# A change to a kernel

A Trainium2 kernel in raw Bass. Each change is traced through the code before it is run; then its result is given, and at the end why.

## The inputs

The reference program's inputs, by name, type and shape:

~~~text
x: float32 [4, 256, 256]
itok_BxS_13_99985: int32 [4, 256]
ctx_2048: float32 [4, 256, 256]
mask_1xSxS2_ff0: float32 [1, 256, 256]
L0_ffn_w1: float32 [1024, 256]
L0_ffn_w2: float32 [256, 1024]
L1_xattn_Wq: float32 [256, 2048]
L1_xattn_bq: float32 [2048]
L1_xattn_Wk: float32 [256, 512]
L1_xattn_bk: float32 [512]
L1_xattn_Wv: float32 [256, 512]
L1_xattn_bv: float32 [512]
L1_xattn_Wo: float32 [2048, 256]
L1_xattn_qn_w: float32 [128]
L1_xattn_kn_w: float32 [128]
L1_ffn_gate_w: float32 [256, 32]
L1_ffn_wg: float32 [32, 256, 96]
L1_ffn_wu: float32 [32, 256, 96]
L1_ffn_wd: float32 [32, 96, 256]
L1_ffn_sg: float32 [256, 192]
L1_ffn_su: float32 [256, 192]
L1_ffn_sd: float32 [192, 256]
~~~

## The kernel

This version passes the check below. Parts that the changes do not touch are left out, as marked.

~~~python
from contextlib import ExitStack
import concourse.bass as bass
from concourse import mybir
F32 = mybir.dt.float32
F32R = mybir.dt.float32r
BF16 = mybir.dt.bfloat16
I32 = mybir.dt.int32
ALU = mybir.AluOpType
ACT = mybir.ActivationFunctionType
AX = mybir.AxisListType
P = 128
MAGIC = 12582912.0
def build_program(nc, x, itok, ctx_in, mask_in, w1, w2, Wq, bq, Wk, bk, Wv, bv, Wo, qn_w, kn_w,
                  gate_w, wg, wu, wd, sg, su, sd, out):
    B, S, D = x.shape
    T = B * S
    NT = T // P
    ND = D // P
# ... lines 19 to 22 left out
    HD = qn_w.shape[0]
    NKV = Wk.shape[1] // HD
    NH = Wq.shape[1] // HD
    G = NH // NKV
    NE, _, FE = wg.shape
    FS = sg.shape[1]
    TOPK = 6
    HALF = T // 2
    NHALF = 2
    LN_EPS, Q_EPS, RMS_EPS = 1e-5, 1e-5, 1e-6
    with ExitStack() as ctx:
        stacks = [ctx]
        def sb(name, shape, dt=F32):
            return stacks[-1].enter_context(nc.sbuf_tensor(name, shape, dt))
        def sem(name):
            return ctx.enter_context(nc.semaphore(name))
        x_sb = sb("x_sb", [P, NT, D])
        xn = sb("xn", [P, NT, D])
        xT_h = sb("xT_h", [P, ND, T], F32R)
        xT_l = sb("xT_l", [P, ND, T], F32R)
        ctxT_h = sb("ctxT_h", [P, ND, T], F32R)
        ctxT_l = sb("ctxT_l", [P, ND, T], F32R)
        ident = sb("ident", [P, P])
# ... lines 46 to 55 left out
        bqT = sb("bqT", [P, NH])
# ... lines 57 to 61 left out
        ps = ctx.enter_context(nc.psum_tensor("ps", [P, 8, 512], F32))
# ... lines 63 to 65 left out
        wo_r = sb("wo_r", [P, G, D])
        wq_h = sb("wq_h", [P, ND, G * HD], F32R)
        wq_l = sb("wq_l", [P, ND, G * HD], F32R)
        wkv_h = sb("wkv_h", [P, ND, 2 * HD], F32R)
        wkv_l = sb("wkv_l", [P, ND, 2 * HD], F32R)
        wo_h = sb("wo_h", [P, G, D], F32R)
        wo_l = sb("wo_l", [P, G, D], F32R)
        kv_sb = sb("kv_sb", [P, 2, 2 * HD])
        k_sq = sb("k_sq", [P, 2, HD])
# ... lines 75 to 77 left out
        k_n = sb("k_n", [P, 2, HD])
        qnb = k_n[:, 0, :]
        kT_h = sb("kT_h", [P, B, S], F32R)
        kT_l = sb("kT_l", [P, B, S], F32R)
        v_h = sb("v_h", [P, B, 2, HD], F32R)
        v_l = sb("v_l", [P, B, 2, HD], F32R)
        q_h = sb("q_h", [P, 2, S], F32R)
        q_l = sb("q_l", [P, 2, S], F32R)
# ... lines 86 to 92 stand in the diff
        pT_h = sb("pT_h", [P, 2, 2, S], F32R)
        pT_l = sb("pT_l", [P, 2, 2, S], F32R)
        oT_h = sb("oT_h", [P, 2, S], F32R)
        oT_l = sb("oT_l", [P, 2, S], F32R)
        layer0 = ExitStack()
        stacks.append(layer0)
        ctx_sb = sb("ctx_sb", [P, NT, D])
        itok_sb = sb("itok_sb", [P, T], I32)
        emask = sb("emask", [P, NE0, T], BF16)
        m_s = sb("m_s", [P, 2, HALF])
        m_t = sb("m_t", [P, 2, HALF])
        m_h = sb("m_h", [P, 3, HALF], F32R)
# ... lines 105 to 111 left out
        w1_q = sb("w1_q", [P, NF, D], BF16)
        w2_q = sb("w2_q", [P, ND, FF], BF16)
        w1T = sb("w1T", [P, ND, FF], BF16)
        w2T = sb("w2T", [P, NF, D], BF16)
        amax = sb("amax", [P, NT])
        arec = sb("arec", [P, NT])
        ascl = sb("ascl", [P, NT])
        adeq = sb("adeq", [P, NT])
        xq = w1_q
        xqT = sb("xqT", [P, ND, T], BF16)
        h_sb = ctx_sb[:, :, :].rearrange("p a b -> p (a b)").rearrange("p (a b) -> p a b", a=2)
        h_q = m_s[:, :, :].rearrange("p a b -> p (a b)").bitcast(BF16).rearrange("p (a b) -> p a b", a=2)
        hT = m_t[:, :, :].rearrange("p a b -> p (a b)").bitcast(BF16).rearrange("p (a f t) -> p a f t", a=2, f=NF)
        hmax = sb("hmax", [P, NT])
        hrec = sb("hrec", [P, NT])
        hscl = sb("hscl", [P, NT])
        hdeq = sb("hdeq", [P, NT])
# ... lines 129 to 131 left out
        GF = EG * FE
        JT = GF // P
        NG = NE // EG
        sel = sb("sel", [3 * NE, NE * FE], BF16)
        cT = sb("cT", [3 * NE, T], BF16)
        wg_r = sb("wg_r", [P, ND, GF])
        wu_r = sb("wu_r", [P, ND, GF])
        wd_r = sb("wd_r", [P, JT, D])
        wg_h = sb("wg_h", [P, 2, ND, GF], F32R)
        wg_l = sb("wg_l", [P, 2, ND, GF], F32R)
        wu_h = sb("wu_h", [P, 2, ND, GF], F32R)
        wu_l = sb("wu_l", [P, 2, ND, GF], F32R)
# ... lines 144 to 151 stand in the diff
        sd_r = sb("sd_r", [FSH, NS, D])
        sgu_h, sgu_l = (w[:, 1, :, :].rearrange("p a b -> p (a b)").rearrange("p (m d f) -> p m d f", m=2, d=ND)
                        for w in (wg_h, wg_l))
        sd_h, sd_l = (w[0:FSH, 1, 0:NS, :] for w in (wd_h, wd_l))
        gs = sb("gs", [P, NT, NE + 2])
        grep = sb("grep", [P, NT, NE + 2])
# ... lines 158 to 160 left out
        gc = sb("gc", [P, NT, NE])
        gparts = sb("gparts", [P, NT, 3, NE], BF16)
# ... lines 163 to 199 left out
        hq_ready = sem("hq_ready")
# ... lines 201 to 203 left out
        x2_ready = sem("x2_ready")
# ... lines 205 to 208 left out
        wq_split = sem("wq_split")
        wo_split = sem("wo_split")
# ... lines 211 to 216 left out
        v_split = sem("v_split")
# ... lines 218 to 220 left out
        q_ps = sem("q_ps")
        q_hi = sem("q_hi")
        q_squared = sem("q_squared")
        q_lo = sem("q_lo")
        q_ss = sem("q_ss")
        q_ve_ready = sem("q_ve_ready")
        q_rs_ready = sem("q_rs_ready")
        s_ps = sem("s_ps")
        s_scaled = sem("s_scaled")
        s_max = sem("s_max")
        s_exp = sem("s_exp")
        s_inv = sem("s_inv")
        s_normed = sem("s_normed")
        pT_ps = sem("pT_ps")
        pT_hi = sem("pT_hi")
        pT_lo = sem("pT_lo")
        o_ps = sem("o_ps")
        o_hi = sem("o_hi")
        o_lo = sem("o_lo")
        y_done = sem("y_done")
        y_added = sem("y_added")
        wo_used = sem("wo_used")
        gw_split = sem("gw_split")
# ... lines 244 to 249 stand in the diff
        cT_ps = sem("cT_ps")
        cT_ready = sem("cT_ready")
        eg_ps = sem("eg_ps")
# ... lines 253 to 268 left out
        pool_waits = sem("pool_waits")
        act_waits = sem("act_waits")
        XT_UNITS = NHALF * ND
        def three(pe, dst, wh, wl, vh, vl, start, stop, **kw):
            pe.matmul(dst, wh, vh, start=start, stop=False, **kw)
# ... lines 274 to 288 stand in the diff
            for n in range(NHALF):
                sp.dma_start(x_sb[:, n * NT // 2:(n + 1) * NT // 2, :],
                             x_v[:, n * NT // 2:(n + 1) * NT // 2, :]).then_inc(load[f"x{n}"], 16)
            sp.dma_start(ctx_sb[:, :, :], ctx_in.rearrange("b (t p) d -> p (b t) d", p=P)).then_inc(load["ctx"], 16)
            sp.dma_start(itok_sb[:, :], itok.rearrange("b s -> (b s)").unsqueeze(0).broadcast_to([P, T])).then_inc(load["itok"], 16)
            sp.dma_start(w1_sb[:, :, :], w1.rearrange("(t p) d -> p t d", p=P)).then_inc(load["w1"], 16)
            sp.dma_start(w2_sb[:, :, :], w2.rearrange("(t p) d -> p t d", p=P)).then_inc(load["w2"], 16)
            sp.dma_start(smalls[0:NH, :], bq.rearrange("(h d) -> h d", d=HD)).then_inc(load["small"], 16)
            sp.dma_start(smalls[NH:NH + 1, :], qn_w.unsqueeze(0)).then_inc(load["small"], 16)
            sp.dma_start(smalls[NH + 1:NH + 2, :], kn_w.unsqueeze(0)).then_inc(load["small"], 16)
            sp.dma_start(bkv[:, 0, :], bk.unsqueeze(0).broadcast_to([P, NKV * HD])).then_inc(load["bkv"], 16)
            sp.dma_start(bkv[:, 1, :], bv.unsqueeze(0).broadcast_to([P, NKV * HD])).then_inc(load["bkv"], 16)
            sp.dma_start(qnb, qn_w.unsqueeze(0).broadcast_to([P, HD])).then_inc(load["knq"], 16)
            sp.dma_start(knq[:, :], kn_w.unsqueeze(0).broadcast_to([P, HD])).then_inc(load["knq"], 16)
            sp.dma_start(mask_sb[:, :, :], mask_in[0].rearrange("(t p) k -> p t k", p=P)).then_inc(load["mask"], 16)
            sp.dma_start(gw_r[:, :, :], gate_w.rearrange("(t p) e -> p t e", p=P)).then_inc(load["gate"], 16)
            def load_heads(kv, after):
                if after:
                    sp.wait_ge(kv_split, kv)
                sp.dma_start(wkv_r[:, :, 0:HD], Wk.rearrange("(t p) n -> p t n", p=P)[:, :, bass.ds(kv * HD, HD)]).then_inc(load["wkv"], 16)
                sp.dma_start(wkv_r[:, :, HD:2 * HD], Wv.rearrange("(t p) n -> p t n", p=P)[:, :, bass.ds(kv * HD, HD)]).then_inc(load["wkv"], 16)
                if after:
                    sp.wait_ge(wq_split, kv * G)
                sp.dma_start(wq_r[:, :, :], Wq.rearrange("(t p) n -> p t n", p=P)[:, :, bass.ds(kv * G * HD, G * HD)]).then_inc(load["wq"], 16)
                if after:
# ... lines 314 to 325 stand in the diff
                    sp.dma_start(wg_r[:, t, :].rearrange("p (e f) -> p e f", f=FE),
                                 wg[bass.ds(g * EG, EG), t * P:(t + 1) * P, :].rearrange("e p f -> p e f")).then_inc(load["moe"], 16)
                    sp.dma_start(wu_r[:, t, :].rearrange("p (e f) -> p e f", f=FE),
                                 wu[bass.ds(g * EG, EG), t * P:(t + 1) * P, :].rearrange("e p f -> p e f")).then_inc(load["moe"], 16)
                sp.dma_start(wd_r[:, :, :], wd_v[:, bass.ds(g * JT, JT), :]).then_inc(load["moe"], 16)
            load_experts(0)
            with sp.Fori(1, NG) as g:
                sp.wait_ge(moe_split, g * 6)
                load_experts(g)
            out_v = out.rearrange("b (t p) d -> p (b t) d", p=P)
            for n in range(NT // 2):
                sp.wait_ge(out_ready, n + 1)
                sp.dma_start(out_v[:, 2 * n:2 * n + 2, :], x_sb[:, 2 * n:2 * n + 2, :]).then_inc(stored, 16)
            sp.wait_ge(stored, 16 * (NT // 2))
        def wait_alone(eng, semaphore, value, passed):
            eng.wait_ge(semaphore, value)
# ... lines 342 to 348 stand in the diff
                    body(i, k, False)
            for k in range(FIRST, FIRST + NSTEP):
                body(NKV - 1, k, True)
        def run_experts(eng, body):
            for k in range(LAG_DOWN):
                body(0, k, False)
            with eng.Fori(0, NG // 2 - 1) as i:
# ... lines 356 to 360 left out
        def _(pool):
            step = [0]
            def link(ins):
                step[0] += 1
                ins.then_inc(pool_step, 1)
                pool.wait_ge(pool_step, step[0])
            link(pool.memset(ident[:, :], 0.0))
            link(pool.affine_select(out=ident[:, :], in_=ident[:, :], compare_op=ALU.not_equal, fill=1.0, base=0,
                                    pattern=[[-1, P]], channel_multiplier=1))
# ... lines 370 to 372 left out
            pool.tensor_copy(identb[:, :], ident[:, :]).then_inc(consts_made, 1)
            pool.wait_ge(consts_made, 1)
            def norm_scale(n):
                pool.wait_ge(stat_ready, n + 1)
                pool.tensor_tensor(rstd[:, :], veps[:, :], neg_half[:, :], ALU.pow).then_inc(rstd_ready, 1)
# ... lines 378 to 381 left out
            for u in range(NE0 * ND * NHALF):
# ... lines 383 to 386 left out
                pool.tensor_tensor(m_t[:, u % 2, :], m_t[:, u % 2, :], emask[:, e, n * HALF:(n + 1) * HALF],
                                   ALU.mult).then_inc(masked, 1)
            def split(h, l, r, done):
                step[0] += 1
# ... lines 391 to 396 stand in the diff
            for h in range(G):
# ... lines 398 to 416 stand in the diff
                pool.tensor_tensor(l, r, h.bitcast(F32), ALU.subtract).then_inc(done, 1)
            def attention(i, k, last):
# ... lines 419 to 425 stand in the diff
                    pool.tensor_copy(v_h[:, b % B, :, :], kv_sb[:, :, HD:2 * HD]).then_inc(v_split, 1)
# ... lines 427 to 447 stand in the diff
                h = k - (NSTEP - G + 1)
                if 0 <= h < G:
                    if h == 0:
                        wait_alone(pool, load["wq"], 16 * i + 32, pool_waits)
# ... lines 452 to 473 stand in the diff
            split(sd_h[:, :, :], sd_l[:, :, :], sd_r[:, :, :], shared_split)
            def split_group(g, slot, first):
                wait_alone(pool, load["moe"], (g + 1) * 16 * (2 * ND + 1), pool_waits)
                if not first:
                    wait_alone(pool, e_down, (g - 1) * UPG + NS * NHALF, pool_waits)
                n = 0
                parts = [(wg_h, wg_l, wg_r, t) for t in range(ND)] + [(wu_h, wu_l, wu_r, t) for t in range(ND)]
                for h, l, r, t in parts:
# ... lines 482 to 484 left out
                    pool.tensor_tensor(l[:, slot, t, :], r[:, t, :], h[:, slot, t, :].bitcast(F32), ALU.subtract).then_inc(moe_split, 1)
                for a, b in ((0, 2), (2, JT)):
                    n += 1
                    pool.tensor_copy(wd_h[:, slot, a:b, :], wd_r[:, a:b, :]).then_inc(moe_chain, 1)
# ... lines 489 to 495 stand in the diff
                split_group(2 * i + 1, 1, False)
        @block.tensor
        def _(pe):
            def to_feature_major(src, dst_sem, bank0, n, ready=None):
                for d in range(ND):
                    for t in range(NT // 2):
                        last = pe.transpose(ps[:, bank0 + ND * n + d, t * P:(t + 1) * P],
                                            src[:, n * NT // 2 + t, d * P:(d + 1) * P], ident[:, :])
# ... lines 504 to 518 left out
            pe.transpose(ps[:, 1, 0:NH + 2], smalls[:, :], ident[0:NH + 2, 0:NH + 2]).then_inc(small_ps, 1)
# ... lines 520 to 532 left out
            def down(u):
                e, f, n = u // (ND * NHALF), u // NHALF % ND, u % NHALF
                pe.wait_ge(m_lo, u + 1)
                for t in range(NT // 2):
                    tile = n * NT // 2 + t
                    last = three(pe, ps[:, 4 + tile // 2, tile % 2 * D:(tile % 2 + 1) * D],
# ... lines 539 to 541 left out
                                 skip_group_check=True)
# ... lines 543 to 575 left out
            def ffn_transpose(t):
                pe.wait_ge(hq_ready, t + 1)
# ... lines 578 to 582 left out
            def ffn_down(t):
                pe.wait_ge(hT_ready, t + 1)
                if t >= 2:
                    pe.wait_ge(x2_ready, t - 1)
# ... lines 587 to 598 left out
            def attention(i, k, last_turn):
                g = NSTEP * i
                def live(j):
                    return j >= 0 and not (last_turn and j >= NSTEP)
# ... lines 603 to 623 stand in the diff
                        pe.wait_ge(kT_lo, B * i + j // G + 1)
                    for t in range(2):
# ... lines 626 to 644 stand in the diff
                    if not (k < FIRST and b == 0):
                        pe.wait_ge(kT_lo, c)
                    tok = (b % B) * S
                    for t in range(2):
                        for d in range(ND):
                            last = three(pe, ps[:, 1, t * 2 * HD:(t + 1) * 2 * HD],
# ... lines 651 to 683 stand in the diff
                        last = pe.transpose(ps[:, 1, t * P:(t + 1) * P], k_n[:, t, :], ident[:, :])
                    last.then_inc(kT_ps, 1)
            run_attention(pe, attention)
# ... lines 687 to 689 left out
            for t in range(NT):
                for d in range(ND):
                    last = three(pe, ps[:, 0, t * NE:(t + 1) * NE], xT_h[:, d, t * P:(t + 1) * P], xT_l[:, d, t * P:(t + 1) * P],
# ... lines 693 to 720 left out
            pe.wait_ge(e_comb, SU)
            for t in range(NT):
                last = pe.transpose(psb[0:3 * NE, 0, t * P:(t + 1) * P],
# ... lines 724 to 730 stand in the diff
                    slot, f, n = k // UPG % 2, k % UPG // NHALF, k % NHALF
                    tok = slice(n * HALF, (n + 1) * HALF)
                    if k % UPG == 0:
                        pe.wait_ge(moe_split, 6 * (2 * i + k // UPG + 1))
                    pe.wait_ge(e_comb, u0 + k - 1)
                    for m, wh, wl, done in ((0, wg_h, wg_l, eg_ps), (1, wu_h, wu_l, eu_ps)):
                        for d in range(ND):
                            last = three(pe, ps[:, 2 * (k % 2) + m, :], wh[:, slot, d, f * P:(f + 1) * P],
                                         wl[:, slot, d, f * P:(f + 1) * P], xT_h[:, d, tok], xT_l[:, d, tok],
# ... lines 740 to 743 left out
                    pe.matmul(ps[:, 2 * (k % 2), :], sel[:, bass.ds(col, P)], cT[:, tok], start=True, stop=True).then_inc(ec_ps, 1)
# ... lines 745 to 762 left out
        def _(act):
            act.wait_ge(consts_made, 1)
            def norm_high(m, bank0):
                for c in range(XT_UNITS):
                    n, d = c // ND, c % ND
                    act.wait_ge(xT_ps, m * XT_UNITS + c + 1)
                    act.activation(xT_h[:, d, n * HALF:(n + 1) * HALF], ps[:, bank0 + c, :], ACT.Copy).then_inc(xT_hi, 1)
            act.wait_ge(load["w1"], 16)
            act.activation(w1_q[:, :, :], w1_sb[:, :, :], ACT.Square, accum_out=wss[:, 0:1]).then_inc(wss_ready, 1)
            act.wait_ge(load["w2"], 16)
            act.activation(w2_q[:, :, :], w2_sb[:, :, :], ACT.Square, accum_out=wss[:, 1:2]).then_inc(wss_ready, 1)
            for c in range(XT_UNITS):
                n, d = c // ND, c % ND
                act.wait_ge(ctxT_ps, c + 1)
                act.activation(ctxT_h[:, d, n * HALF:(n + 1) * HALF], ps[:, 4 + c, :], ACT.Copy).then_inc(ctxT_hi, 1)
            norm_high(0, 0)
            act.wait_ge(small_ps, 1)
            act.activation(bqT[:, :], ps[:, 1, 0:NH], ACT.Copy).then_inc(small_ready, 1)
# ... lines 781 to 802 left out
            act.activation(xqT[:, 0, :], psb[:, 4, :], ACT.Copy).then_inc(xqT_ready, 1)
# ... lines 804 to 808 left out
            for t in range(NT):
# ... lines 810 to 812 left out
                if t >= 2:
                    act.wait_ge(hq_ready, t - 1)
                act.activation(h_sb[:, t % 2, :], ps[:, 2 * (t % 2):2 * (t % 2) + 2, :].rearrange("p a b -> p (a b)"),
# ... lines 816 to 818 left out
            hT_copy(NT - 1)
            norm_high(1, 0)
            def attention(i, k, last_turn):
# ... lines 822 to 862 stand in the diff
            run_attention(act, attention)
            norm_high(2, 0)
            act.wait_ge(gate_ps, 1)
            act.activation(gs[:, :, 0:NE], ps[:, 0, 0:NT * NE].rearrange("p (t e) -> p t e", e=NE), ACT.Sigmoid).then_inc(gate_sig, 1)
            SU = NS * NHALF
            for u in range(SU + 1):
# ... lines 869 to 873 left out
                if u >= 1:
# ... lines 875 to 878 left out
                    act.activation(e_h[0:FSH, j % 3, :], e_s[0:FSH, j % 2, :], ACT.Copy).then_inc(e_hi, 1)
            act.wait_ge(cT_ps, 1)
            act.activation(cT[:, :], psb[0:3 * NE, 0, :], ACT.Copy).then_inc(cT_ready, 1)
            def experts(i, k, last_turn):
                u0 = UNITS * i + SU
                j = k - 1
                if j >= 0 and not (last_turn and j >= UNITS):
                    act.wait_ge(e_comb, u0 + j + 1)
                    act.wait_ge(e_down, u0 + j - 2)
                    act.activation(e_h[:, j % 3, :], e_s[:, j % 2, :], ACT.Copy).then_inc(e_hi, 1)
# ... lines 889 to 893 left out
            for n in range(NHALF):
                act.wait_ge(e_down, NG * UPG + SU - 1 + n)
                for d in range(ND):
                    act.activation(yT[:, d, n * HALF:(n + 1) * HALF], ps[:, 4 + ND * n + d, :], ACT.Copy).then_inc(yT_ready, 1)
        @block.vector
        def _(dve):
            step = [0]
            def link(ins):
                step[0] += 1
                ins.then_inc(dve_step, 1)
                dve.wait_ge(dve_step, step[0])
# ... lines 905 to 1000 left out
            dve.tensor_scalar(adeq[:, :], amax[:, :], 1.0 / 127.0, wirms[:, 0:1], ALU.mult, ALU.mult).then_inc(act_scale_ready, 1)
# ... lines 1002 to 1006 left out
            dve.tensor_scalar(xq[:, :, :], xn[:, :, :], -MAGIC, None, ALU.add).then_inc(xq_ready, 1)
            dve.wait_ge(xqT_ps, 2)
            dve.tensor_copy(xqT[:, 1, :], psb[:, 5, :]).then_inc(xqT_ready, 1)
            def ffn_out(t):
                dve.wait_ge(y_ps, t + 1)
                dve.scalar_tensor_tensor(out=x_sb[:, t, :], in0=ps[:, 6 + t % 2, 0:D], scalar=hdeq[:, t:t + 1],
                                         in1=x_sb[:, t, :], op0=ALU.mult, op1=ALU.add).then_inc(x2_ready, 1)
            for t in range(NT):
# ... lines 1015 to 1022 left out
                dve.tensor_scalar(h_sb[:, t % 2, :], h_sb[:, t % 2, :], -128.0, MAGIC, ALU.max, ALU.add).then_inc(h_round, 1)
# ... lines 1024 to 1027 left out
            dve.wait_ge(x2_ready, NT)
            for t in range(NT):
                last = stats(t)
            link(last)
# ... lines 1032 to 1035 left out
            dve.wait_ge(load["bkv"], 32)
            dve.wait_ge(knq_made, 1)
            dve.memset(nmax[:, :, :], 0.0).then_inc(y_added, 1)
            def attention(i, k, last_turn):
# ... lines 1040 to 1076 stand in the diff
                    if k > 0:
                        dve.wait_ge(v_split, 2 * c)
                    for t in range(2):
                        last = dve.tensor_tensor(kv_sb[:, t, :].rearrange("p (a h) -> p a h", a=2),
# ... lines 1081 to 1101 stand in the diff
                    if k > 0:
                        dve.wait_ge(kT_ps, c)
                    for t in range(2):
# ... lines 1105 to 1110 stand in the diff
            dve.wait_ge(y_added, B * NKV + 1)
            for t in range(NT):
                last = stats(t)
            link(last)
# ... lines 1115 to 1117 left out
            dve.memset(gs[:, :, NE:NE + 2], -1.0)
            dve.wait_ge(gate_sig, 1)
            for t in range(NT):
                last = dve.max(gtop[:, t, :], gs[:, t, 0:NE])
# ... lines 1122 to 1137 left out
            for u in range(SU + 1):
                if u >= 1:
                    j = u - 1
                    dve.wait_ge(e_hi, j + 1)
                    dve.tensor_tensor(e_l[0:FSH, j % 3, :], e_s[0:FSH, j % 2, :], e_h[0:FSH, j % 3, :].bitcast(F32),
                                      ALU.subtract).then_inc(e_lo, 1)
                if u < SU:
                    dve.wait_ge(e_silu, u + 1)
                    dve.wait_ge(eu_ps, u + 1)
                    dve.tensor_tensor(e_s[0:FSH, u % 2, :], e_s[0:FSH, u % 2, :], ps[0:FSH, 2 * (u % 2) + 1, :],
                                      ALU.mult).then_inc(e_comb, 1)
            def experts(i, k, last_turn):
                u0 = UNITS * i + SU
                j = k - 1
                if j >= 0 and not (last_turn and j >= UNITS):
                    dve.wait_ge(e_hi, u0 + j + 1)
                    dve.tensor_tensor(e_l[:, j % 3, :], e_s[:, j % 2, :], e_h[:, j % 3, :].bitcast(F32), ALU.subtract).then_inc(e_lo, 1)
                if not (last_turn and k >= UNITS):
                    dve.wait_ge(e_silu, u0 + k + 1)
                    dve.wait_ge(eu_ps, u0 + k + 1)
                    dve.tensor_tensor(e_s[:, k % 2, :], e_s[:, k % 2, :], ps[:, 2 * (k % 2) + 1, :], ALU.mult).then_inc(e_mult, 1)
# ... lines 1159 to 1187 left out
~~~

## The check

Each version is built for the chip and then run in the instruction-level simulator with its race detector on. The run must end, and the outputs must be finite and agree with the reference within bounds. A version can fail by a data race, a semaphore race, a deadlock, NaN or inf, wrong values, a read of memory that it has not written, or a refusal by the build. The simulator fills memory that was never written with NaN and refuses most reads of bytes that still belong to an earlier tile. The race detector takes semaphore waits and drains, with what follows from them, as order. Queue order serves between TensorE's matmuls and transposes, except in the row-tile case below; on another engine it does not order a compute instruction's write after an earlier compute instruction's read, whatever the distance. It also counts as data races, when nothing orders them, two engines on one PSUM bank and 32-partition quadrant, reads included; two matmuls from different row tiles of one tiling mode into one bank and quadrant; and two Pool instructions in which different Q7 cores both read or both write the same 16 partitions, the cores being counted from each operand's start partition. A wait on an engine's compute instruction covers its earlier compute instructions. Most reads of SBUF or PSUM bytes last written under another tensor's name are refused, padding included.

## Change 1, to the kernel above

~~~diff
--- before.py
+++ after.py
@@ -86,7 +86,7 @@
         q_sq = sb("q_sq", [P, S])
         q_ve = sb("q_ve", [P, 2, 2])
         q_rs = sb("q_rs", [P, 2, 2])
-        sc = sb("sc", [P, 2, 2, S])
+        sc = sb("sc", [P, 3, 2, S])
         nmax = sb("nmax", [P, 2, 2])
         esum = sb("esum", [P, 2, 2])
         einv = sb("einv", [P, 2, 2])
@@ -144,8 +144,8 @@
         wd_h = sb("wd_h", [P, 2, JT, D], F32R)
         wd_l = sb("wd_l", [P, 2, JT, D], F32R)
         e_s = sb("e_s", [P, 2, HALF])
-        e_h = sb("e_h", [P, 3, HALF], F32R)
-        e_l = sb("e_l", [P, 3, HALF], F32R)
+        e_h, e_l = (c[:, :, :].rearrange("p a b -> p (a b)")[:, 0:3 * HALF].rearrange("p (a b) -> p a b", a=3)
+                    for c in (ctxT_h, ctxT_l))
         NS = 2
         FSH = FS // NS
         sgu_r = sb("sgu_r", [P, 2, ND, FS])
@@ -244,6 +244,7 @@
         shared_split = sem("shared_split")
         moe_split = sem("moe_split")
         sel_made = sem("sel_made")
+        sel_copied = sem("sel_copied")
         gate_ps = sem("gate_ps")
         gate_sig = sem("gate_sig")
         parts_ready = sem("parts_ready")
@@ -274,15 +275,15 @@
             pe.matmul(dst, wh, vl, start=False, stop=False, **kw)
             return pe.matmul(dst, wl, vh, start=False, stop=stop, **kw)
         block = ctx.enter_context(nc.Block())
-        LAG_S, LAG_T, LAG_PV, LAG_WO = 1, 3, 4, 5
-        LAG_EXP = 2
+        LAG_Q, LAG_S, LAG_MAX, LAG_EXP, LAG_T, LAG_PV, LAG_WO = 1, 2, 3, 4, 5, 6, 7
         NSTEP = B * G
         FIRST = LAG_WO
         UPG = JT * NHALF
         UNITS = 2 * UPG
         LAG_DOWN = 2
+        KV_LEAD = 3
         def kv_batch(k):
-            return (k + 3) // G if k % G == 1 else None
+            return (k + KV_LEAD) // G if (k + KV_LEAD) % G == 0 else None
         @block.sync
         def _(sp):
             x_v = x.rearrange("b (t p) d -> p (b t) d", p=P)
@@ -314,12 +315,15 @@
                     sp.wait_ge(wo_split, kv * G)
                 sp.dma_start(wo_r[:, :, :], Wo.rearrange("(h p) n -> p h n", p=P)[:, bass.ds(kv * G, G), :]).then_inc(load["wo"], 16)
             load_heads(0, False)
-            with sp.Fori(1, NKV) as kv:
-                load_heads(kv, True)
             sp.wait_ge(x2_ready, NT)
+            sp.wait_ge(sel_made, 1)
+            for part in range(1, 3):
+                sp.dma_start(sel[part * NE:(part + 1) * NE, :], sel[0:NE, :]).then_inc(sel_copied, 16)
             for n, w in enumerate((sg, su)):
                 sp.dma_start(sgu_r[:, n, :, :], w.rearrange("(t p) f -> p t f", p=P)).then_inc(load["shared"], 16)
             sp.dma_start(sd_r[:, :, :], sd.rearrange("(t p) d -> p t d", p=FSH)).then_inc(load["shared"], 16)
+            with sp.Fori(1, NKV) as kv:
+                load_heads(kv, True)
             wd_v = wd.rearrange("e f d -> (e f) d").rearrange("(j p) d -> p j d", p=P)
             def load_experts(g):
                 for t in range(ND):
@@ -342,7 +346,7 @@
             if not isinstance(value, int):
                 eng.sem_inc(passed, 1)
         def run_attention(eng, body):
-            for k in range(FIRST):
+            for k in range(-KV_LEAD, FIRST):
                 body(0, k, False)
             with eng.Fori(0, NKV - 1) as i:
                 for k in range(FIRST, FIRST + NSTEP):
@@ -391,6 +395,7 @@
                 pool.tensor_copy(h, r).then_inc(pool_step, 1)
                 pool.wait_ge(pool_step, step[0])
                 pool.tensor_tensor(l, r, h.bitcast(F32), ALU.subtract).then_inc(done, 1)
+            norm_scale(1)
             pool.wait_ge(load["wkv"], 32)
             split(wkv_h[:, :, :], wkv_l[:, :, :], wkv_r[:, :, :], kv_split)
             pool.wait_ge(load["wq"], 16)
@@ -398,19 +403,25 @@
                 split(wq_h[:, :, h * HD:(h + 1) * HD], wq_l[:, :, h * HD:(h + 1) * HD],
                       wq_r[:, :, h * HD:(h + 1) * HD], wq_split)
             pool.wait_ge(load["wo"], 16)
-            for h in range(G):
-                split(wo_h[:, h, :], wo_l[:, h, :], wo_r[:, h, :], wo_split)
             pool.wait_ge(load["gate"], 16)
             split(gw_h[:, :, :], gw_l[:, :, :], gw_r[:, :, :], gw_split)
             pool.wait_ge(load["knq"], 32)
             pool.tensor_tensor(knq[:, :], knq[:, :], qnb, ALU.mult).then_inc(knq_made, 1)
-            norm_scale(1)
             for t in range(NT):
                 pool.wait_ge(h_round, t + 1)
                 if t >= 2:
                     pool.wait_ge(hT_ps, t - 1)
-                pool.tensor_scalar(h_q[:, t % 2, :], h_sb[:, t % 2, :], -MAGIC, None, ALU.add).then_inc(hq_ready, 1)
+                pool.tensor_scalar(h_q[:, t % 2, :], h_sb[:, t % 2, :], 1.0, -MAGIC, ALU.mult, ALU.add).then_inc(hq_ready, 1)
+                if t < G:
+                    split(wo_h[:, t, :], wo_l[:, t, :], wo_r[:, t, :], wo_split)
             norm_scale(2)
+            pool.wait_ge(x2_ready, NT)
+            s_v = sel[0:NE, :]
+            link(pool.memset(s_v, 1.0))
+            link(pool.affine_select(out=s_v, in_=s_v, compare_op=ALU.is_ge, fill=0.0, base=0,
+                                    pattern=[[1, NE * FE]], channel_multiplier=-FE))
+            pool.affine_select(out=s_v, in_=s_v, compare_op=ALU.is_ge, fill=0.0, base=FE - 1,
+                               pattern=[[-1, NE * FE]], channel_multiplier=FE).then_inc(sel_made, 1)
             def split_in_loop(h, l, r, done, value):
                 pool.tensor_copy(h, r).then_inc(chain, 1)
                 pool.wait_ge(chain, value)
@@ -419,7 +430,6 @@
                 def live(j):
                     return j >= 0 and not (last and j >= NSTEP)
                 b = kv_batch(k - 1)
-                b = 0 if k == 0 else b
                 if b is not None and not (last and b >= B):
                     c = B * i + b
                     wait_alone(pool, kv_biased, c + 1, pool_waits)
@@ -427,21 +437,22 @@
                     pool.wait_ge(v_split, 2 * c + 1)
                     pool.tensor_tensor(v_l[:, b % B, :, :], kv_sb[:, :, HD:2 * HD], v_h[:, b % B, :, :].bitcast(F32),
                                        ALU.subtract).then_inc(v_split, 1)
+                j = k - LAG_EXP
+                if live(j):
+                    wait_alone(pool, s_inv, NSTEP * i + j + 1, pool_waits)
+                    for t in range(2):
+                        pool.tensor_scalar(sc[:, j % 3, t, :], sc[:, j % 3, t, :], einv[:, j % 2, t:t + 1], 1.0,
+                                           ALU.mult, ALU.mult).then_inc(s_normed, 1)
+                if b is not None and not (last and b >= B):
                     pool.wait_ge(k_ve_ready, c + 1)
                     pool.tensor_tensor(k_rs[:, :], k_ve[:, :], neg_half[:, 0:2], ALU.pow).then_inc(k_rs_ready, 1)
-                j = k - LAG_S
+                j = k - LAG_Q
                 if live(j):
                     pool.wait_ge(q_ve_ready, NSTEP * i + j + 1)
                     pool.tensor_tensor(q_rs[:, j % 2, :], q_ve[:, j % 2, :], neg_half[:, 0:2], ALU.pow).then_inc(q_rs_ready, 1)
-                j = k - LAG_EXP
-                if live(j):
-                    wait_alone(pool, s_inv, NSTEP * i + j + 1, pool_waits)
-                    for t in range(2):
-                        pool.tensor_scalar(sc[:, j % 2, t, :], sc[:, j % 2, t, :], einv[:, j % 2, t:t + 1], 1.0,
-                                           ALU.mult, ALU.mult).then_inc(s_normed, 1)
                 if last or k < FIRST:
                     return
-                if k == 4 * (B - 1) - 3 + 1:
+                if k == G * (B - 1) - KV_LEAD + 1:
                     wait_alone(pool, load["wkv"], 32 * i + 64, pool_waits)
                     wait_alone(pool, kv_ps, B * i + B, pool_waits)
                     split_in_loop(wkv_h[:, :, :], wkv_l[:, :, :], wkv_r[:, :, :], kv_split, 9 * i + 1)
@@ -452,22 +463,15 @@
                     wait_alone(pool, q_ps, NSTEP * i + NSTEP - G + h + 1, pool_waits)
                     split_in_loop(wq_h[:, :, h * HD:(h + 1) * HD], wq_l[:, :, h * HD:(h + 1) * HD],
                                   wq_r[:, :, h * HD:(h + 1) * HD], wq_split, 9 * i + 2 + h)
-                hs = [k - 18] if 18 <= k < 20 else [2, 3] if k == 20 else []
+                end = LAG_WO + NSTEP - 1
+                hs = [k - end + 2] if end - 2 <= k < end else [2, 3] if k == end else []
                 for h in hs:
                     if h == 0:
                         wait_alone(pool, load["wo"], 16 * i + 32, pool_waits)
                     wait_alone(pool, wo_used, NSTEP * i + NSTEP - G + h + 1, pool_waits)
                     split_in_loop(wo_h[:, h, :], wo_l[:, h, :], wo_r[:, h, :], wo_split, 9 * i + 6 + h)
             run_attention(pool, attention)
-            for part in range(3):
-                s_v = sel[part * NE:(part + 1) * NE, :]
-                link(pool.memset(s_v, 1.0))
-                link(pool.affine_select(out=s_v, in_=s_v, compare_op=ALU.is_ge, fill=0.0, base=0,
-                                        pattern=[[1, NE * FE]], channel_multiplier=-FE))
-                last = pool.affine_select(out=s_v, in_=s_v, compare_op=ALU.is_ge, fill=0.0, base=FE - 1,
-                                          pattern=[[-1, NE * FE]], channel_multiplier=FE)
-                last.then_inc(sel_made, 1)
-                pool.wait_ge(sel_made, part + 1)
+            norm_scale(3)
             pool.wait_ge(load["shared"], 48)
             split(sgu_h[:, 0, :, :], sgu_l[:, 0, :, :], sgu_r[:, 0, :, :], shared_split)
             split(sgu_h[:, 1, :, :], sgu_l[:, 1, :, :], sgu_r[:, 1, :, :], shared_split)
@@ -489,7 +493,6 @@
                     pool.wait_ge(moe_chain, g * 6 + n)
                     pool.tensor_tensor(wd_l[:, slot, a:b, :], wd_r[:, a:b, :], wd_h[:, slot, a:b, :].bitcast(F32), ALU.subtract).then_inc(moe_split, 1)
             split_group(0, 0, True)
-            norm_scale(3)
             split_group(1, 1, False)
             with pool.Fori(1, NG // 2) as i:
                 split_group(2 * i, 0, False)
@@ -603,21 +606,48 @@
                 j = k - LAG_T
                 if live(j):
                     pe.wait_ge(s_normed, 2 * (g + j) + 2)
-                    if k >= FIRST or j >= 2:
+                    if j >= 2:
                         pe.wait_ge(pT_lo, g + j - 1)
                     for kt in range(2):
                         for t in range(2):
                             last = pe.transpose(ps[:, 4 + j % 2, kt * S + t * P:kt * S + (t + 1) * P],
-                                                sc[:, j % 2, t, kt * P:(kt + 1) * P], ident[:, :])
+                                                sc[:, j % 3, t, kt * P:(kt + 1) * P], ident[:, :])
                     last.then_inc(pT_ps, 1)
-                j = k - LAG_S
+                j = k - LAG_PV
+                if live(j):
+                    b = j // G % B
+                    pe.wait_ge(pT_lo, g + j + 1)
+                    if j % G == 0:
+                        pe.wait_ge(v_split, 2 * (B * i + j // G + 1))
+                    if j >= 1:
+                        pe.wait_ge(o_lo, g + j)
+                    for kt in range(2):
+                        last = three(pe, ps[:, 6, 0:S], v_h[:, b, kt, :], v_l[:, b, kt, :], pT_h[:, j % 2, kt, :],
+                                     pT_l[:, j % 2, kt, :], kt == 0, kt == 1)
+                    last.then_inc(o_ps, 1)
+                j = k - LAG_WO
+                if live(j):
+                    h = j % G
+                    if j < G:
+                        pe.wait_ge(wo_split, G * i + h + 1)
+                    pe.wait_ge(o_lo, g + j + 1)
+                    if h == 0:
+                        pe.wait_ge(y_added, B * i + j // G + 1)
+                    for t in range(2):
+                        last = three(pe, ps[:, 7, t * D:(t + 1) * D], oT_h[:, j % 2, t * P:(t + 1) * P],
+                                     oT_l[:, j % 2, t * P:(t + 1) * P], wo_h[:, h, :], wo_l[:, h, :],
+                                     h == 0 and t == 0, h == G - 1, skip_group_check=True)
+                    last.then_inc(wo_used, 1)
+                j = k - LAG_Q
                 if live(j):
                     pe.wait_ge(q_squared, g + j + 1)
                     pe.wait_ge(q_lo, g + j + 1)
                     for t in range(2):
                         last = pe.matmul(ps[:, 0, S + t:S + t + 1], q_sq[:, t * P:(t + 1) * P], ones[:, 0:1], start=True, stop=True)
                     last.then_inc(q_ss, 1)
-                    if k >= FIRST or j >= 2:
+                j = k - LAG_S
+                if live(j):
+                    if j >= 2:
                         pe.wait_ge(s_scaled, g + j - 1)
                     b = j // G % B
                     if j % G == 0:
@@ -626,19 +656,20 @@
                         last = three(pe, ps[:, 2 + j % 2, t * S:(t + 1) * S], q_h[:, j % 2, t * P:(t + 1) * P],
                                      q_l[:, j % 2, t * P:(t + 1) * P], kT_h[:, b, :], kT_l[:, b, :], True, True)
                     last.then_inc(s_ps, 1)
-                j = k - LAG_PV
-                if live(j):
-                    b = j // G % B
-                    pe.wait_ge(pT_lo, g + j + 1)
-                    if j % G == 0:
-                        pe.wait_ge(v_split, 2 * (B * i + j // G + 1))
-                    if k >= FIRST or j >= 1:
-                        pe.wait_ge(o_lo, g + j)
-                    for kt in range(2):
-                        last = three(pe, ps[:, 6, 0:S], v_h[:, b, kt, :], v_l[:, b, kt, :], pT_h[:, j % 2, kt, :],
-                                     pT_l[:, j % 2, kt, :], kt == 0, kt == 1)
-                    last.then_inc(o_ps, 1)
-                b = 0 if k == 0 else kv_batch(k)
+                j = k
+                if live(j):
+                    b, h = j // G % B, j % G
+                    if j % G == j:
+                        pe.wait_ge(wq_split, G * i + h + 1)
+                    elif j >= NSTEP:
+                        pe.wait_ge(wq_split, G * i + G + h + 1)
+                    if j >= 1:
+                        pe.wait_ge(q_ve_ready, g + j)
+                    for d in range(ND):
+                        last = three(pe, ps[:, 0, 0:S], wq_h[:, d, h * HD:(h + 1) * HD], wq_l[:, d, h * HD:(h + 1) * HD],
+                                     xT_h[:, d, b * S:(b + 1) * S], xT_l[:, d, b * S:(b + 1) * S], d == 0, d == ND - 1)
+                    last.then_inc(q_ps, 1)
+                b = kv_batch(k)
                 if b is not None and not (last_turn and b >= B):
                     c = B * i + b
                     pe.wait_ge(kv_split, i + b // B + 1)
@@ -651,33 +682,7 @@
                                          ctxT_h[:, d, tok + t * P:tok + (t + 1) * P], ctxT_l[:, d, tok + t * P:tok + (t + 1) * P],
                                          wkv_h[:, d, :], wkv_l[:, d, :], d == 0, d == ND - 1)
                     last.then_inc(kv_ps, 1)
-                j = k
-                if live(j):
-                    b, h = j // G % B, j % G
-                    if j % G == j:
-                        pe.wait_ge(wq_split, G * i + h + 1)
-                    elif j >= NSTEP:
-                        pe.wait_ge(wq_split, G * i + G + h + 1)
-                    if k >= FIRST or j >= 1:
-                        pe.wait_ge(q_ve_ready, g + j)
-                    for d in range(ND):
-                        last = three(pe, ps[:, 0, 0:S], wq_h[:, d, h * HD:(h + 1) * HD], wq_l[:, d, h * HD:(h + 1) * HD],
-                                     xT_h[:, d, b * S:(b + 1) * S], xT_l[:, d, b * S:(b + 1) * S], d == 0, d == ND - 1)
-                    last.then_inc(q_ps, 1)
-                j = k - LAG_WO
-                if live(j):
-                    h = j % G
-                    if j < G:
-                        pe.wait_ge(wo_split, G * i + h + 1)
-                    pe.wait_ge(o_lo, g + j + 1)
-                    if h == 0:
-                        pe.wait_ge(y_added, B * i + j // G + 1)
-                    for t in range(2):
-                        last = three(pe, ps[:, 7, t * D:(t + 1) * D], oT_h[:, j % 2, t * P:(t + 1) * P],
-                                     oT_l[:, j % 2, t * P:(t + 1) * P], wo_h[:, h, :], wo_l[:, h, :],
-                                     h == 0 and t == 0, h == G - 1, skip_group_check=True)
-                    last.then_inc(wo_used, 1)
-                b = 0 if k == 0 else kv_batch(k - 1)
+                b = kv_batch(k - 2)
                 if b is not None and not (last_turn and b >= B):
                     pe.wait_ge(k_normed, B * i + b + 1)
                     for t in range(2):
@@ -724,7 +729,7 @@
                                     gparts[:, t, :, :].rearrange("p a e -> p (a e)"), identb[:, :])
             last.then_inc(cT_ps, 1)
             pe.wait_ge(cT_ready, 1)
-            pe.wait_ge(sel_made, 3)
+            pe.wait_ge(sel_copied, 32)
             def experts(i, k, last_turn):
                 u0 = UNITS * i + SU
                 if not (last_turn and k >= UNITS):
@@ -822,41 +827,40 @@
                 g = NSTEP * i
                 def live(j):
                     return j >= 0 and not (last_turn and j >= NSTEP)
+                j = k - LAG_Q
+                if live(j):
+                    if j >= 2:
+                        wait_alone(act, s_ps, g + j - 1, act_waits)
+                    wait_alone(act, q_ps, g + j + 1, act_waits)
+                    head = G * i + j % G + G * (j // NSTEP)
+                    act.activation(q_h[:, j % 2, :], ps[:, 0, 0:S], ACT.Identity, bias=bqT[:, bass.ds(head, 1)]).then_inc(q_hi, 1)
+                    if j >= 1:
+                        wait_alone(act, q_ss, g + j, act_waits)
+                    act.activation(q_sq[:, :], ps[:, 0, 0:S], ACT.Square, bias=bqT[:, bass.ds(head, 1)]).then_inc(q_squared, 1)
+                j = k - LAG_EXP
+                if live(j):
+                    act.wait_ge(s_max, g + j + 1)
+                    for t in range(2):
+                        last = act.activation(sc[:, j % 3, t, :], sc[:, j % 3, t, :], ACT.Exp, bias=nmax[:, j % 2, t:t + 1],
+                                              accum_out=esum[:, j % 2, t:t + 1])
+                    last.then_inc(s_exp, 1)
                 j = k - LAG_T
                 if live(j):
                     act.wait_ge(pT_ps, g + j + 1)
-                    if k >= FIRST or j >= 2:
+                    if j >= 2:
                         act.wait_ge(o_ps, g + j - 1)
                     act.activation(pT_h[:, j % 2, :, :].rearrange("p a b -> p (a b)"), ps[:, 4 + j % 2, :], ACT.Copy).then_inc(pT_hi, 1)
-                j = k - LAG_EXP
-                if live(j):
-                    act.wait_ge(s_max, g + j + 1)
-                    for t in range(2):
-                        last = act.activation(sc[:, j % 2, t, :], sc[:, j % 2, t, :], ACT.Exp, bias=nmax[:, j % 2, t:t + 1],
-                                              accum_out=esum[:, j % 2, t:t + 1])
-                    last.then_inc(s_exp, 1)
                 j = k - LAG_PV
                 if live(j):
                     act.wait_ge(o_ps, g + j + 1)
                     act.activation(oT_h[:, j % 2, :], ps[:, 6, 0:S], ACT.Copy).then_inc(o_hi, 1)
-                b = 0 if k == 0 else kv_batch(k)
+                b = kv_batch(k - 1)
                 if b is not None and not (last_turn and b >= B):
                     act.wait_ge(kv_biased, B * i + b + 1)
                     for t in range(2):
                         last = act.activation(k_sq[:, t, :], kv_sb[:, t, 0:HD], ACT.Square, accum_out=k_ss[:, t:t + 1])
                     last.then_inc(k_squared, 1)
-                j = k
-                if live(j):
-                    b, h = j // G % B, j % G
-                    if k >= FIRST or j >= 2:
-                        wait_alone(act, s_ps, g + j - 1, act_waits)
-                    wait_alone(act, q_ps, g + j + 1, act_waits)
-                    head = G * i + h + G * (j // NSTEP)
-                    act.activation(q_h[:, j % 2, :], ps[:, 0, 0:S], ACT.Identity, bias=bqT[:, bass.ds(head, 1)]).then_inc(q_hi, 1)
-                    if k >= FIRST or j >= 1:
-                        wait_alone(act, q_ss, g + j, act_waits)
-                    act.activation(q_sq[:, :], ps[:, 0, 0:S], ACT.Square, bias=bqT[:, bass.ds(head, 1)]).then_inc(q_squared, 1)
-                b = 0 if k == 0 else kv_batch(k - 1)
+                b = kv_batch(k - 3)
                 if b is not None and not (last_turn and b >= B):
                     act.wait_ge(kT_ps, B * i + b + 1)
                     act.activation(kT_h[:, b % B, :], ps[:, 1, 0:S], ACT.Copy).then_inc(kT_hi, 1)
@@ -1040,37 +1044,36 @@
                 g = NSTEP * i
                 def live(j):
                     return j >= 0 and not (last_turn and j >= NSTEP)
-                j = k - LAG_S
-                if live(j):
-                    dve.wait_ge(q_ss, g + j + 1)
-                    dve.tensor_scalar(q_ve[:, j % 2, :], ps[:, 0, S:S + 2], HD * RMS_EPS, None, ALU.add).then_inc(q_ve_ready, 1)
-                j = k - LAG_EXP
-                if live(j):
-                    dve.wait_ge(s_exp, g + j + 1)
-                    dve.reciprocal(einv[:, j % 2, :], esum[:, j % 2, :]).then_inc(s_inv, 1)
-                j = k - LAG_T
-                if live(j):
-                    dve.wait_ge(pT_hi, g + j + 1)
-                    dve.tensor_tensor(pT_l[:, j % 2, :, :].rearrange("p a b -> p (a b)"), ps[:, 4 + j % 2, :],
-                                      pT_h[:, j % 2, :, :].rearrange("p a b -> p (a b)").bitcast(F32), ALU.subtract).then_inc(pT_lo, 1)
-                j = k - LAG_PV
-                if live(j):
-                    dve.wait_ge(o_hi, g + j + 1)
-                    dve.tensor_tensor(oT_l[:, j % 2, :], ps[:, 6, 0:S], oT_h[:, j % 2, :].bitcast(F32), ALU.subtract).then_inc(o_lo, 1)
-                j = k - LAG_S
+                j = k - LAG_MAX
                 if live(j):
                     dve.wait_ge(s_ps, g + j + 1)
                     dve.wait_ge(q_rs_ready, g + j + 1)
-                    if k >= FIRST or j >= 2:
-                        dve.wait_ge(pT_ps, g + j - 1)
+                    if j >= 3:
+                        dve.wait_ge(pT_ps, g + j - 2)
                     for t in range(2):
-                        last = dve.scalar_tensor_tensor(out=sc[:, j % 2, t, :], in0=ps[:, 2 + j % 2, t * S:(t + 1) * S],
+                        last = dve.scalar_tensor_tensor(out=sc[:, j % 3, t, :], in0=ps[:, 2 + j % 2, t * S:(t + 1) * S],
                                                         scalar=q_rs[:, j % 2, t:t + 1], in1=mask_sb[:, t, :],
                                                         op0=ALU.mult, op1=ALU.add)
                     last.then_inc(s_scaled, 1)
+                j = k - LAG_Q
+                if live(j):
+                    head = G * i + j % G + G * (j // NSTEP)
+                    dve.wait_ge(q_squared, g + j + 1)
+                    dve.scalar_tensor_tensor(out=q_l[:, j % 2, :], in0=ps[:, 0, 0:S], scalar=bqT[:, bass.ds(head, 1)],
+                                             in1=q_h[:, j % 2, :].bitcast(F32), op0=ALU.add, op1=ALU.subtract).then_inc(q_lo, 1)
+                j = k - LAG_MAX
+                if live(j):
                     dve.wait_ge(s_scaled, g + j + 1)
-                    dve.tensor_reduce(nmax[:, j % 2, :], sc[:, j % 2, :, :], AX.X, ALU.max, negate=True).then_inc(s_max, 1)
-                b = 0 if k == 0 else kv_batch(k)
+                    dve.tensor_reduce(nmax[:, j % 2, :], sc[:, j % 3, :, :], AX.X, ALU.max, negate=True).then_inc(s_max, 1)
+                j = k - LAG_EXP
+                if live(j):
+                    dve.wait_ge(s_exp, g + j + 1)
+                    dve.reciprocal(einv[:, j % 2, :], esum[:, j % 2, :]).then_inc(s_inv, 1)
+                j = k - LAG_Q
+                if live(j):
+                    dve.wait_ge(q_ss, g + j + 1)
+                    dve.tensor_scalar(q_ve[:, j % 2, :], ps[:, 0, S:S + 2], HD * RMS_EPS, None, ALU.add).then_inc(q_ve_ready, 1)
+                b = kv_batch(k - 1)
                 if b is not None and not (last_turn and b >= B):
                     c = B * i + b
                     dve.wait_ge(kv_ps, c + 1)
@@ -1081,21 +1084,25 @@
                                                  ps[:, 1, t * 2 * HD:(t + 1) * 2 * HD].rearrange("p (a h) -> p a h", a=2),
                                                  bkv[:, :, bass.ds((i + b // B) * HD, HD)], ALU.add)
                     last.then_inc(kv_biased, 1)
+                j = k - LAG_T
+                if live(j):
+                    dve.wait_ge(pT_hi, g + j + 1)
+                    dve.tensor_tensor(pT_l[:, j % 2, :, :].rearrange("p a b -> p (a b)"), ps[:, 4 + j % 2, :],
+                                      pT_h[:, j % 2, :, :].rearrange("p a b -> p (a b)").bitcast(F32), ALU.subtract).then_inc(pT_lo, 1)
+                j = k - LAG_PV
+                if live(j):
+                    dve.wait_ge(o_hi, g + j + 1)
+                    dve.tensor_tensor(oT_l[:, j % 2, :], ps[:, 6, 0:S], oT_h[:, j % 2, :].bitcast(F32), ALU.subtract).then_inc(o_lo, 1)
+                if b is not None and not (last_turn and b >= B):
                     dve.wait_ge(k_squared, c + 1)
                     dve.tensor_scalar(k_ve[:, :], k_ss[:, :], 1.0 / HD, RMS_EPS, ALU.mult, ALU.add).then_inc(k_ve_ready, 1)
-                j = k
-                if live(j):
-                    head = G * i + j % G + G * (j // NSTEP)
-                    dve.wait_ge(q_squared, g + j + 1)
-                    dve.scalar_tensor_tensor(out=q_l[:, j % 2, :], in0=ps[:, 0, 0:S], scalar=bqT[:, bass.ds(head, 1)],
-                                             in1=q_h[:, j % 2, :].bitcast(F32), op0=ALU.add, op1=ALU.subtract).then_inc(q_lo, 1)
                 j = k - LAG_WO
                 if live(j) and j % G == G - 1:
                     b = j // G
                     dve.wait_ge(wo_used, g + j + 1)
                     xb = x_sb[:, 2 * b:2 * b + 2, :].rearrange("p a b -> p (a b)")
                     dve.tensor_tensor(xb, xb, ps[:, 7, :], ALU.add).then_inc(y_added, 1)
-                b = 0 if k == 0 else kv_batch(k - 1)
+                b = kv_batch(k - 2)
                 if b is not None and not (last_turn and b >= B):
                     c = B * i + b
                     dve.wait_ge(k_rs_ready, c + 1)
@@ -1105,6 +1112,9 @@
                         last = dve.scalar_tensor_tensor(out=k_n[:, t, :], in0=kv_sb[:, t, 0:HD], scalar=k_rs[:, t:t + 1],
                                                         in1=knq[:, :], op0=ALU.mult, op1=ALU.mult)
                     last.then_inc(k_normed, 1)
+                b = kv_batch(k - 3)
+                if b is not None and not (last_turn and b >= B):
+                    c = B * i + b
                     dve.wait_ge(kT_hi, c + 1)
                     dve.tensor_tensor(kT_l[:, b % B, :], ps[:, 1, 0:S], kT_h[:, b % B, :].bitcast(F32), ALU.subtract).then_inc(kT_lo, 1)
             run_attention(dve, attention)
~~~

### Trace

**Step 1. Inventory, in diff order.**
- `sc` goes from 2 to 3 slots of [2, S].
- `e_h`, `e_l` become views of `ctxT_h`, `ctxT_l`.
- New semaphore `sel_copied`.
- Lags become Q 1, S 2, MAX 3, EXP 4, T 5, PV 6, WO 7, so `FIRST` is 7. `KV_LEAD = 3`, and `kv_batch` is rewritten.
- SP: two DMAs copy `sel[0:NE]` to the other parts; the head loads move behind the shared loads.
- `run_attention` begins at k = -3.
- Pool: `norm_scale(1)` moves earlier; the `wo` splits enter the h_q loop; h_q takes two ops; `sel` is built once before attention; `s_normed` uses `sc[:, j % 3]`; the wkv and wo reload steps are recomputed; `norm_scale(3)` moves up.
- PE: sections reordered, T reads `sc[:, j % 3]`, q_ss and S are separated, k transposes follow `kv_batch(k - 2)`, and the sel wait is 32.
- ACT and DVE: same sections at new lags; guards become `j >= 2` or `j >= 3`; kT work moves to `kv_batch(k - 3)`.

**Step 2. Sizes.** `ps` banks hold 512 fp32. Copying `ps[:, 4 + j % 2, :]` into a [2, S] slot gives S = 256. HALF fills a bank, so T = 1024 and B = 4. The old constants `4 * (B - 1) - 3 + 1` and `hs = [2, 3] if k == 20` give G = 4, and 5 + 16 - 1 = 20 confirms NSTEP = 16. ND is D / P = 2, since two D-wide halves fill a bank.

**Step 3. `e_h` over `ctxT_h`.** The view takes 3 * 512 = 1536 of 2 * 1024 = 2048 elements, under the same tensor's name. Could a write overtake a kv matmul's read? The expert chain starts from `eg_ps`, issued by PE after all kv matmuls. A wait on a PE instruction covers its earlier ones, so no overlap arises.

**Step 4. kv schedule.** `kv_batch` gives 0 at k = -3, 1 at 1, 2 at 5, 3 at 9, 4 at 13, 5 at 17, 6 at 21. A turn k = 7..22 has b = 3, 4, 5, 6. With k - 2 and k - 3 it has 2, 3, 4, 5. In the next turn c = 4(i+1) + 2 = 4i + 6 follows on. Negative arguments down to -6 leave remainders 3, 2, 1, so no stray b = -1. Bank 1 runs kv, bias, transposes (behind `k_normed`), ACT copy, then DVE `kT_lo`. The next kv matmul waits `kT_lo` c, reached one step earlier.

**Step 5. Reloads.** wkv splits at k = 10 after `kv_ps` 4i + 4, issued at k = 9. wq heads split at k = 13..16, after j = 12 + h; PE uses them at j = 16 + h behind `wq_split`. wo splits at k = 20, 21, 22, 22 against `wo_used` for j = 12..15, issued at k = 19..22. Chain values 9i + 1, 2..5, 6..9 stay in order.

**Step 6. Is there a cycle of waits within a step?** PE q_ss needs DVE q_lo of the same step. Ahead of that DVE waits only for `s_ps` of PE's step k - 1 and `q_rs_ready` of Pool's step k - 2. PE q needs `q_ve_ready` j, which DVE gives after `s_exp` (ACT's exp waits for the previous step's `s_max`) and after q_ss. Pool's `s_inv` follows the same step's exp. Each edge points to something earlier, so no deadlock is visible.

**Step 7. q buffers.** `q_h[:, j % 2]` is guarded by `s_ps` g + j - 1, and `q_sq` by `q_ss` g + j. `q_rs` slot j is written after `q_ve_ready` j + 1, which DVE posts after scaling j - 2 in the same step. Two slots and NSTEP = 16 agree in parity from turn to turn.

**Step 8. Three slots of `sc` over turns.** Do slots agree where j restarts? The loop body is built once per k with a static j, and only g = 16i changes. Unit 16i + j with j = 16..19 is addressed as j - 16 in the next turn. But 16 % 3 = 1, so the slots shift:
- Unit 18: scaled at k = 21 as j = 18, slot 0; exp and normalised at k = 22 in slot 0. T comes at k = 7 of the next turn as j = 2 and reads slot 2.
- Unit 19: scaled at k = 22 as j = 19, slot 1. Exp comes at k = 7 as j = 3, on slot 0.
- Unit 20: scaled at k = 7 as j = 4, into slot 1, over unit 19's scores.

With two slots 16 % 2 = 0 kept this consistent; with three nothing does. It needs a second turn, which the `NKV` loops imply (`Fori(1, NKV)` and `Fori(0, NKV - 1)`).

**Step 9. Does the shift break an order as well as values?** ACT's exp of unit 19 reads and writes slot 0 after `act.wait_ge(s_max, g + j + 1)`, i.e. 20. That orders it after DVE's reduce of unit 19. Pool's normalisation of unit 18 in slot 0, at k = 22, waits `s_inv` 19 and posts `s_normed`. ACT's earlier waits at k = 7 are `s_ps` and `q_ps` for unit 22 and `q_ss` 22. PE issued that q matmul at k = 22, behind `q_ve_ready` 22, which DVE posted without waiting for Pool's unit-18 `s_normed`. PE's T at k = 22 waited for `s_normed` only up to unit 17. So Pool's write and ACT's read and write of slot 0 have nothing between them.

**Step 10. A second pair.** DVE's scaling of unit 20 writes slot 1, which the reduce of unit 19 read at k = 22. DVE waits `s_ps` 21, `q_rs_ready` 21 and `pT_ps` 18. PE's S for unit 20 precedes its wait on `q_ve_ready` 22, and none of the three follows that reduce. Queue order on DVE does not order a write after an earlier read, so this pair is open too. PE's T of unit 18 reads slot 2, last touched for unit 17, which is stale but written data.

**Step 11. The rest.** `sel`: links order the Pool writes, `sel_made` orders the DMAs, and `x2_ready` precedes Pool's reuse of layer-0 space. The Trainium skill's page "DMA: Bandwidth & Descriptors" says only the full increment shows that data landed; two DMAs and a wait for 32 meet that. `norm_scale(3)` needs DVE's stats after attention, which need no shared split. The h_q form x * 1.0 - MAGIC gives the same value. `sc` grows by 2 KiB while 12 KiB of `e_h`, `e_l` goes; the layer-0 total cannot be formed.

**Step 12. Weighing.** The schedule itself closes, but `j % 3` does not carry over a turn of 16. Unordered accesses to `sc` slots appear at the first turn boundary on every schedule (Pool against ACT, and DVE write after DVE read). Wrong probabilities follow, but only show at the output. The race detector should report first.

Verdict before the run: it fails with a data race (chance of passing: 3 in 100).

### Result

The version failed with a data race.

~~~text
RaceCondition: Single-core race (core 0)
READ(sc) without proper synchronization with prior op WRITE(sc) which is Pool instruction #156, but this READ is only synchronized with Pool instructions through #150.
Prior Instruction I-561 :  PL TensorScalarPtr out=[dt.float32@sc_set:[[1536, 128], [1, 256]]] in=[dt.float32@sc_set:[[1536, 128], [1, 256]], dt.float32@einv_set:[[4, 128], [1, 1]], 1] op0=AluOpType.mult reverse0=False op1=AluOpType.mult reverse1=False apply_transpose=False is_tensor_scalar_addr=False is_scalar_tensor_tensor=False is_tensor_tensor_scan=False negate_second_output=False  update:S[s_normed]++1
Current Instruction I-4060 : ACT Activation wait:S[s_max]>=R[Activation_tmp_4057] out=[dt.float32@sc_set:[[1536, 128], [1, 256]], dt.float32@esum_set+2:[[4, 128], [1, 1]]] in=[dt.float32@sc_set:[[1536, 128], [1, 256]], dt.float32@nmax_set+2:[[4, 128], [1, 1]], 1, 0] func=ActivationFunctionType.Exp 
~~~

## Trying a fix

Steps 8 and 9 found it: the message's Pool write of `sc` under `s_normed` and ACT's Exp after `s_max` meet in slot 0, at offset 0 in both accesses, because 16 % 3 = 1. Four slots divide `NSTEP`, and `xn`, likely idle throughout attention, holds exactly four.

~~~diff
--- before.py
+++ after.py
@@ -87,5 +87,5 @@
         q_ve = sb("q_ve", [P, 2, 2])
         q_rs = sb("q_rs", [P, 2, 2])
-        sc = sb("sc", [P, 3, 2, S])
+        sc = xn[:, :, :].rearrange("p a b -> p (a b)").rearrange("p (s t k) -> p s t k", s=4, t=2)
         nmax = sb("nmax", [P, 2, 2])
         esum = sb("esum", [P, 2, 2])
@@ -442,5 +442,5 @@
                     wait_alone(pool, s_inv, NSTEP * i + j + 1, pool_waits)
                     for t in range(2):
-                        pool.tensor_scalar(sc[:, j % 3, t, :], sc[:, j % 3, t, :], einv[:, j % 2, t:t + 1], 1.0,
+                        pool.tensor_scalar(sc[:, j % 4, t, :], sc[:, j % 4, t, :], einv[:, j % 2, t:t + 1], 1.0,
                                            ALU.mult, ALU.mult).then_inc(s_normed, 1)
                 if b is not None and not (last and b >= B):
@@ -612,5 +612,5 @@
                         for t in range(2):
                             last = pe.transpose(ps[:, 4 + j % 2, kt * S + t * P:kt * S + (t + 1) * P],
-                                                sc[:, j % 3, t, kt * P:(kt + 1) * P], ident[:, :])
+                                                sc[:, j % 4, t, kt * P:(kt + 1) * P], ident[:, :])
                     last.then_inc(pT_ps, 1)
                 j = k - LAG_PV
@@ -842,5 +842,5 @@
                     act.wait_ge(s_max, g + j + 1)
                     for t in range(2):
-                        last = act.activation(sc[:, j % 3, t, :], sc[:, j % 3, t, :], ACT.Exp, bias=nmax[:, j % 2, t:t + 1],
+                        last = act.activation(sc[:, j % 4, t, :], sc[:, j % 4, t, :], ACT.Exp, bias=nmax[:, j % 2, t:t + 1],
                                               accum_out=esum[:, j % 2, t:t + 1])
                     last.then_inc(s_exp, 1)
@@ -1052,5 +1052,5 @@
                         dve.wait_ge(pT_ps, g + j - 2)
                     for t in range(2):
-                        last = dve.scalar_tensor_tensor(out=sc[:, j % 3, t, :], in0=ps[:, 2 + j % 2, t * S:(t + 1) * S],
+                        last = dve.scalar_tensor_tensor(out=sc[:, j % 4, t, :], in0=ps[:, 2 + j % 2, t * S:(t + 1) * S],
                                                         scalar=q_rs[:, j % 2, t:t + 1], in1=mask_sb[:, t, :],
                                                         op0=ALU.mult, op1=ALU.add)
@@ -1065,5 +1065,5 @@
                 if live(j):
                     dve.wait_ge(s_scaled, g + j + 1)
-                    dve.tensor_reduce(nmax[:, j % 2, :], sc[:, j % 3, :, :], AX.X, ALU.max, negate=True).then_inc(s_max, 1)
+                    dve.tensor_reduce(nmax[:, j % 2, :], sc[:, j % 4, :, :], AX.X, ALU.max, negate=True).then_inc(s_max, 1)
                 j = k - LAG_EXP
                 if live(j):
~~~

Units j and j - 16 now share a slot, and the `pT_ps` guard, kept at j - 3, is stricter than four slots need. The view needs no new space and frees 6 KiB. Its first write follows `s_ps`, likely behind every transpose of `xn`; the next norm waits for the last `y_added`. The risk is a left-out line that uses `xn` during attention, or a later fault that the race hid. Chance of passing: 83 in 100.

The patched version passed the check.

The run confirms that four slots close the race; the patched version was not run on a chip. That `xn` is idle in attention was a guess at left-out lines: the pass bears out the sharing, not idleness. The patch cures the fault but gives up separate storage for `sc`. The kept `pT_ps` guard holds nothing back: PE issues T of unit j - 3 before S of unit j, so the wait on `s_ps` already covers it. Choosing the slot by `(i + j) % 3` would also keep each unit in one slot; it was neither built nor run.

## Why change 1 failed

The rule comes from the code: a unit in flight across the turn, in a slot chosen by j alone, keeps that slot only if the slot count divides `NSTEP`, because `run_attention` restarts j. Two slots divided it before the change.

A chip would be harmed. By the code the exp takes the wrong unit's values in any timing, and the Trainium skill's architecture page calls unsynchronised access to the same memory a real hazard. The wrong values were not run.

The trace in hindsight. Steps 8 and 9 decided it.

Step 10 is false: "so this pair is open too". At k = 22, `kv_batch(21)` is 6. ACT waits `kv_biased`, a DVE instruction after unit 19's reduce, and DVE then waits `k_squared`. The reduce is therefore covered before unit 20 is scaled.

Step 12 repeats it: "and DVE write after DVE read". Only Pool against ACT stands of the two.

Step 6 says that ahead of `q_lo` DVE "waits only for `s_ps` of PE's step k - 1 and `q_rs_ready`". It also waits `pT_ps, g + j - 2`, likewise from PE's step k - 1, and `q_squared` of ACT's same step. Neither closes a cycle, so the step's conclusion stands, and the patched version ran to its end. Step 1's list of guards leaves out ACT's `j >= 1` before its wait on `q_ss`, which changes nothing here.

Step 11's `norm_scale(3)` and layer-0 remarks lean on left-out lines. The message settles the missing order in step 9; the stale and overwritten scores of steps 8 and 10 follow from the code, but the run stopped at the race before any output was compared. The patched version's slots line up, so it has neither.

To carry over. When a rotating buffer's slot count changes in a loop whose unit index restarts each turn, check that the units per turn are a multiple of the new count, or that the slot is chosen by the running unit number, and follow the units still in flight across the turn boundary. Before calling a same-engine pair open, look for waits that engine makes between the two accesses.
